# A change to a kernel

A Trainium2 kernel in Tile. Each change is traced through the code before it is run; then its result is given, and at the end why.

## The inputs

From the reference program:

~~~python
kernel_name = 'mk_conv_seq_d2_conv_nchw64_a5f704'
~~~

The reference program's inputs, by name, type and shape:

~~~text
x: float32 [8, 64, 64, 64]
L0_conv_wq: float32 [64, 64]
L0_conv_bq: float32 [64]
L0_conv_wk: float32 [64, 64]
L0_conv_bk: float32 [64]
L0_conv_wv: float32 [64, 64]
L0_conv_bv: float32 [64]
L1_conv_move1: float32 [1, 64, 1, 1]
L1_conv_w1: float32 [64, 64, 1, 1]
L1_conv_cb1: float32 [64]
L1_conv_gamma1: float32 [64]
L1_conv_beta1: float32 [64]
L1_conv_rm1: float32 [64]
L1_conv_rv1: float32 [64]
L1_conv_move3: float32 [1, 64, 1, 1]
L1_conv_w3: float32 [64, 64, 3, 3]
L1_conv_cb3: float32 [64]
L1_conv_gamma3: float32 [64]
L1_conv_beta3: float32 [64]
L1_conv_rm3: float32 [64]
L1_conv_rv3: float32 [64]
L1_conv_move5: float32 [1, 64, 1, 1]
L1_conv_w5: float32 [64, 64, 5, 5]
L1_conv_cb5: float32 [64]
L1_conv_gamma5: float32 [64]
L1_conv_beta5: float32 [64]
L1_conv_rm5: float32 [64]
L1_conv_rv5: float32 [64]
L1_conv_gw: float32 [64, 16]
L1_conv_gb: float32 [64]
~~~

## The kernel

This version passes the check below. Parts that the changes do not touch are left out, as marked.

~~~python
from contextlib import ExitStack
import concourse.bass as bass
import concourse.tile as tile
from concourse import mybir
from concourse._compat import with_exitstack
from concourse.masks import make_identity
F32 = mybir.dt.float32
BF16 = mybir.dt.bfloat16
I32 = mybir.dt.int32
AF = mybir.ActivationFunctionType
ALU = mybir.AluOpType
AX = mybir.AxisListType
PSUM = bass.MemoryType.PSUM
P = 128
C = 64
HH = 64
N = HH * HH
KS = (1, 3, 5)
QB = 512
NQ = N // QB
NK = N // P
ROWS = QB // HH
SPLIT = [slice(0, 224), slice(224, QB)]
H = C
BN_EPS = 1e-5
TAPS = [[(r, c) for r in range(k) for c in range(k)] for k in KS]
FIRST = [0, 1, 10, 35]
DRAM_TILES = (5, 11, 17, 23)
# ... lines 29 to 34 stand in the diff
    n_pairs = x.shape[0] * x.shape[1] // P
    xf = x.rearrange("b c h w -> (b c) (h w)")
    of = out.rearrange("b c h w -> (b c) (h w)")
    img = [slice(0, C), slice(C, P)]
    cp = ctx.enter_context(tc.tile_pool(name="const", bufs=1))
    xp = ctx.enter_context(tc.tile_pool(name="xp", bufs=2))
    bp = ctx.enter_context(tc.tile_pool(name="blocks", bufs=10))
    ep = ctx.enter_context(tc.tile_pool(name="ep", bufs=5))
    fp = ctx.enter_context(tc.tile_pool(name="fp", bufs=1))
    sm = ctx.enter_context(tc.tile_pool(name="small", bufs=2))
    dp = ctx.enter_context(tc.tile_pool(name="dram", bufs=2, space=bass.MemoryType.DRAM))
    ps_s = ctx.enter_context(tc.tile_pool(name="ps_s", bufs=2, space=PSUM))
    ps_a = ctx.enter_context(tc.tile_pool(name="ps_a", bufs=1, space=PSUM))
    ps_m = ctx.enter_context(tc.tile_pool(name="ps_m", bufs=2, space=PSUM))
    def m_tile(name):
        return ps_m.tile([P, QB], F32, tag="m", name=name)
    def x_tile(name):
        return xp.tile([P, N], F32, tag="x", name=f"x_{name}")
    def load_x(name, rows, queues=(nc.sync,)):
        xt = x_tile(name)
        for c in range(4):
            cols = bass.ts(c, N // 4)
            queues[c % len(queues)].dma_start(out=xt[:, cols], in_=xf[rows, cols])
        return xt
    wqv_s = cp.tile([P, P + 21], F32, tag="wqv", name="wqv_s")
    wq_s, vec = wqv_s[:, 0:P], wqv_s[:, P:]
    wk_s = cp.tile([P, P], F32, tag="wk", name="wk_s")
    wv_s = cp.tile([P, P], F32, tag="wv", name="wv_s")
    gw_s = cp.tile([P, P], F32, tag="gw", name="gw_s")
    w_all = xp.tile([P, 35 * C], F32, tag="x", name="w_all")
    w_tap = xp.tile([P, FIRST[3], C], F32, tag="v", name="w_tap")
    nc.scalar.dma_start(out=wqv_s, in_=wqv)
    nc.sync.dma_start(out=wk_s, in_=wk)
    xt = load_x("0", slice(0, P), (nc.sync, nc.scalar, nc.sync, nc.sync))
    nc.sync.dma_start(out=wv_s, in_=wv)
    taps = [slice(0, C), slice(C, 10 * C), slice(10 * C, 35 * C)]
    def load_weights():
        nc.vector.memset(w_all[:, 0:1], 0.0)
        for n in (0, 1, 2):
            for h in range(2):
                nc.sync.dma_start(
                    out=w_all[img[h], taps[n]], in_=(w1, w3, w5)[n].rearrange("o i a b -> o (i a b)")
                )
        for h in range(2):
            nc.sync.dma_start(out=w_tap[img[h]], in_=wtap)
        nc.sync.dma_start(out=gw_s, in_=gw)
    move, cb, gamma = vec[:, 0:3], vec[:, 3:6], vec[:, 6:9]
    beta, rm, rv = vec[:, 9:12], vec[:, 12:15], vec[:, 15:18]
    bq_s, bv_s, gb_s = vec[:, 18:19], vec[:, 19:20], vec[:, 20:21]
    ones = cp.tile([P, P], F32, tag="ones", name="ones")
    nc.vector.memset(ones, 1.0)
    ident = cp.tile([P, P], F32, tag="ident", name="ident")
    make_identity(nc, ident)
    wu = cp.tile([P, P], F32, tag="wu", name="wu")
    nc.gpsimd.memset(wu, 0.0)
    rec = cp.tile([P, 8], F32, tag="rec", name="rec")
    fit = cp.tile([P, 2, n_pairs * (NQ + 1) + 1], F32, tag="fit", name="fit")
    lim = cp.tile([P, 3], F32, tag="lim", name="lim")
    nc.vector.memset(lim[:, 0:1], -LOW)
    nc.vector.memset(lim[:, 1:2], HIGH)
    wt = cp.tile([P, FIRST[3], C], BF16, tag="wt", name="wt")
    wc = {
        k: cp.tile([P, k + 3, k * C], BF16, tag=f"wc{k}", name=f"wc{k}") for k in KS[1:]
    }
    pads = [k // 2 for k in KS]
    W3, W5 = HH + 2, HH + 4
    sy = [[]] + [
        [
            cp.tile([P, HH + k - 1, HH + k - 1], BF16, tag=f"s{k}", name=f"s{k}")
        ]
        for k in KS[1:]
    ]
    for t, pad in [(t, pad) for ts, pad in zip(sy, pads) for t in ts]:
        nc.gpsimd.memset(t[:, 0:pad, :], 0.0)
        nc.gpsimd.memset(t[:, HH + pad :, :], 0.0)
        nc.gpsimd.memset(t[:, pad : HH + pad, 0:pad], 0.0)
        nc.gpsimd.memset(t[:, pad : HH + pad, HH + pad :], 0.0)
    mm = cp.tile([P, P], F32, tag="mm", name="mm")
    kb = cp.tile([P, 1], F32, tag="kb", name="kb")
    bv2 = cp.tile([P, 1], F32, tag="bv2", name="bv2")
    ngb = cp.tile([P, 1], F32, tag="ngb", name="ngb")
    inv = cp.tile([P, 3], F32, tag="inv", name="inv")
    def warm(n):
        t = m_tile("warm")
        for _ in range(n):
            nc.tensor.matmul(t[:, 0:P], ones, ones, start=True, stop=True)
    def projection():
        t = m_tile("mm_p")
        nc.tensor.matmul(t[:, 0:P], wq_s, wk_s, start=True, stop=True)
        nc.vector.tensor_copy(mm, t[:, 0:P])
    def key_bias():
        t = m_tile("kb_p")
        nc.tensor.matmul(t[:, 0:1], wk_s, bq_s, start=True, stop=True)
        nc.vector.tensor_copy(kb, t[:, 0:1])
    def vectors():
        nc.vector.tensor_scalar(inv, rv, BN_EPS, None, ALU.add)
        nc.vector.tensor_scalar(bv2, bv_s, 2.0, None, ALU.mult)
        nc.vector.tensor_scalar(ngb, gb_s, -1.0, None, ALU.mult)
        nc.scalar.activation(inv, inv, AF.Sqrt)
        nc.scalar.activation(lim[:, 2:3], ones[:, 0:1], AF.Exp)
    sf = cp.tile([P, 3], F32, tag="sf", name="sf")
    nm = cp.tile([P, 3], F32, tag="nm", name="nm")
    def weight_mean(n):
        one = slice(n, n + 1)
        nc.vector.tensor_reduce(nm[:, one], w_all[:, taps[n]], AX.X, ALU.add, negate=True)
        nc.vector.tensor_scalar(nm[:, one], nm[:, one], 1.0 / (C * KS[n] ** 2), None, ALU.mult)
    def weight_scale(n):
        one = slice(n, n + 1)
        nc.vector.tensor_reduce(
            sf[:, one], w_all[:, taps[n]], AX.X, ALU.add, apply_absolute_value=True
# ... lines 145 to 150 left out
    def norms():
        nc.vector.reciprocal(inv, inv)
# ... lines 153 to 159 left out
        nc.vector.tensor_reduce(shift, sh3, AX.X, ALU.add)
    diag = cp.tile([C, 3, C], F32, tag="diag", name="diag")
    nmb = cp.tile([P, 3, C], F32, tag="nmb", name="nmb")
    def mean_rows():
        for n in range(3):
            nc.vector.tensor_scalar(diag[:, n, :], ident[0:C, 0:C], nm[0:C, n : n + 1], None, ALU.mult)
    def mean_rows_out():
        pm = m_tile("nmb_p")
        nc.tensor.matmul(
            pm[:, 0 : 3 * C], ones[0:C, :], diag.rearrange("p n c -> p (n c)"), start=True, stop=True
        )
        nc.vector.tensor_copy(nmb, pm[:, 0 : 3 * C].rearrange("p (n c) -> p n c", c=C))
    def centre(n):
        ws = w_tap[:, FIRST[n] : FIRST[n + 1], :]
        nc.vector.tensor_tensor(
            ws, ws, nmb[:, n : n + 1, :].broadcast_to([P, len(TAPS[n]), C]), ALU.add
# ... lines 176 to 181 left out
        at = FIRST[k // 2] + k * r
# ... lines 183 to 211 left out
    class Pair:
        def __init__(self, name, xt):
            self.name, self.x = name, xt
            self.dma = nc.sync.dma_start
            self.xs = sm.tile([P, 8], F32, tag="xs", name=f"xs_{name}")
# ... lines 217 to 219 left out
        def tile(self, pool, tag, i, shape=(P, QB), dtype=F32):
            return pool.tile(list(shape), dtype, tag=tag, name=f"{tag}_{self.name}_{i}")
        def mean_part(self, c, cols, scalar=False):
            if scalar:
                junk = sm.tile([P, N // 4], BF16, tag="cl", name=f"mean_{self.name}_{c}")
                nc.scalar.activation(
                    junk[:, 0 : cols.stop - cols.start],
                    self.x[:, cols],
                    AF.Identity,
                    accum_out=self.xs[:, c : c + 1],
                )
            else:
                nc.vector.tensor_reduce(self.xs[:, c : c + 1], self.x[:, cols], AX.X, ALU.add)
        def mean_sum(self, parts=4):
            self.xm = self.tile(sm, "xm", 0, (P, 1))
            nc.vector.tensor_reduce(self.xm, self.xs[:, 0:parts], AX.X, ALU.add)
        def mean_scores(self):
            self.pm = m_tile(f"pm_{self.name}")
            for b in range(2):
                nc.tensor.matmul(
                    self.pm[img[b], 0:1], mm[img[b], img[b]], self.xm[img[b]], start=True, stop=True
                )
        def mean_scores_out(self):
            self.mx = self.tile(sm, "mx", 0, (P, 1))
            nc.vector.tensor_scalar(self.mx, self.pm[:, 0:1], 1.0 / N, None, ALU.mult)
        def minus_mean_scores(self):
            self.nmx = self.tile(sm, "nmx", 0, (P, 1))
            nc.vector.tensor_scalar(self.nmx, self.pm[:, 0:1], -1.0 / N, None, ALU.mult)
        def value_tiles(self):
            self.v = self.tile(xp, "v", 0, (P, NK, P))
            wx = self.wx = self.tile(sm, "wx", 0, (P, C + 2))
            for b in range(2):
                nc.vector.tensor_copy(wx[img[b], 0:C], wv_s[img[b], img[b]])
        def value_weights(self, tiles=True):
            if tiles:
                self.value_tiles()
            else:
                nc.vector.tensor_scalar(
                    self.wx[:, C + 1 : C + 2], self.pm[:, 0:1], -1.0 / (8 * N), None, ALU.mult
                )
            nc.vector.tensor_tensor(self.wx[:, C : C + 1], self.mx, kb, ALU.add)
        def early_queries(self, qb):
            q = self.q[qb] = self.tile(sm, "q", qb)
            nc.vector.tensor_copy(q[img[0]], self.pq[0][img[0]])
            nc.scalar.copy(q[img[1]], self.pq[1][img[1]])
        def early_values(self):
            pv = self.pv = acc_banks(f"pv_{self.name}_e")
            for i in range(4):
                for h in range(2):
                    for b in range(2):
                        nc.tensor.matmul(
                            pv[b][img[h], i * C : (i + 1) * C],
                            self.x[img[b], bass.ds(i * P + h * H, H)],
                            self.wx[img[b], 0:C],
                            start=True,
                            stop=True,
                        )
        def early_values_out(self):
            for b in range(2):
                nc.scalar.copy(
                    self.v[:, 0:4, img[b]], self.pv[b][:, 0 : 4 * C].rearrange("p (t c) -> p t c", c=C)
                )
        def early_columns(self, i0):
            if i0 == 0:
                self.add = self.tile(sm, "add", 0, (P, 2, 4, 2))
            pb = misc_banks(f"pb_{self.name}_e{i0}")
            for i in range(2):
                for h in range(2):
                    for b in range(2):
                        nc.tensor.matmul(
                            pb[b][img[h], 2 * i : 2 * i + 2],
                            self.x[img[b], bass.ds((i0 + i) * P + h * H, H)],
                            self.wx[img[b], C : C + 2],
                            start=True,
                            stop=True,
                        )
            for b in range(2):
                nc.vector.tensor_copy(
                    self.add[:, b, i0 : i0 + 2], pb[b][:, 0:4].rearrange("p (t c) -> p t c", c=2)
                )
        def early_exponentials(self, ps, j):
            e = ep.tile([P, 2, QB], F32, tag="e", name=f"e_{self.name}_e{j}")
            for b in range(2):
                nc.scalar.activation(
                    e[:, b, :], ps[:, b, :], AF.Exp, scale=1.0 / 8.0, bias=self.add[:, b, j, 1:2]
                )
            return e
        def early_unary(self):
            self.eu = self.tile(sm, "eu", 0, (P, 2, NK))
            nc.scalar.activation(self.eu[:, :, 0:4], self.add[:, :, :, 0], AF.Exp)
        def mean_to_queries(self, qb):
# ... lines 311 to 339 stand in the diff
            nc.vector.tensor_tensor(
                tv,
                self.v[:, 4 * g : 4 * g + 4, :].rearrange("p t (b c) -> p b t c", b=2),
                self.eu[:, :, 4 * g : 4 * g + 4].unsqueeze(3).broadcast_to([P, 2, 4, C]),
                ALU.mult,
            )
            if g == 0:
                self.vu = t
            else:
                if g == 1:
                    old, self.vu = self.vu, self.tile(fp, "vu", 0)
                else:
                    old = self.vu
                nc.vector.tensor_tensor(self.vu, old, t, ALU.add)
        def unary_sum(self):
            for w in (2 * P, P):
                nc.vector.tensor_tensor(
                    self.vu[:, 0:w], self.vu[:, 0:w], self.vu[:, w : 2 * w], ALU.add
# ... lines 358 to 376 stand in the diff
            for b in range(2):
                nc.vector.tensor_scalar(wu[img[b], img[b]], ones[img[b], 0:C], u[img[b]], None, ALU.mult)
            us = self.tile(sm, "us", 0, (P, NQ))
            ux = self.tile(sm, "ux", 0, (P, NQ))
            um = self.tile(sm, "um", 0, (P, NQ))
            def logits(nb, again):
                pu = m_tile(f"pu_{self.name}_{nb}_{again}")
                nc.tensor.matmul(pu, wu, self.x[:, bass.ts(nb, QB)], start=True, stop=True)
                return pu
            for nb in range(NQ):
                nc.vector.tensor_reduce(um[:, nb : nb + 1], logits(nb, 0), AX.X, ALU.max)
            top = self.tile(sm, "top", 0, (P, 1))
            nc.vector.tensor_reduce(top, um, AX.X, ALU.max, negate=True)
            for nb in range(NQ):
                one = slice(nb, nb + 1)
                eu = self.tile(sm, "cl", f"e{nb}")
                nc.scalar.activation(eu, logits(nb, 1), AF.Exp, bias=top, accum_out=us[:, one])
                nc.vector.scalar_tensor_tensor(
                    eu, eu, 1.0, self.x[:, bass.ts(nb, QB)], ALU.mult, ALU.mult, accum_out=ux[:, one]
                )
            su = self.tile(sm, "su", 1, (P, 1))
            xu = self.tile(sm, "xu", 0, (P, 1))
            nc.vector.tensor_reduce(su, us, AX.X, ALU.add)
            nc.vector.tensor_reduce(xu, ux, AX.X, ALU.add)
            nc.vector.reciprocal(su, su)
            nc.vector.tensor_tensor(xu, xu, su, ALU.mult)
            po = m_tile(f"pw_{self.name}")
            nc.tensor.matmul(po[:, 0:1], wv_s, xu, start=True, stop=True)
            self.ou = self.tile(sm, "ou", 0, (P, 1))
            nc.vector.tensor_tensor(self.ou, po[:, 0:1], bv2, ALU.add)
        def check(self, r, i, sides=(0, 1)):
            w = r.shape[-1]
            for side in sides:
                if w <= 8:
                    junk = self.tile(sm, "ck", f"{i}_{side}", (P, 8), BF16)
                else:
                    junk = self.tile(fp, "rc", f"ck_{i}_{side}", dtype=BF16)
                nc.scalar.activation(
                    junk[:, 0:w],
                    r,
                    AF.Sign,
                    bias=lim[:, side : side + 1],
                    scale=1.0 - 2.0 * side,
                    accum_out=fit[:, side, i : i + 1],
                )
        def query_tiles(self, qb, two=None):
            self.pq = (two or misc_banks)(f"pq_{self.name}_{qb}")
        def queries(self, qb, b):
            nc.tensor.matmul(
                self.pq[b][img[b], :],
                mm[img[b], img[b]],
                self.x[img[b], bass.ts(qb, QB)],
                start=True,
                stop=True,
            )
        def queries_out(self, qb):
            q = self.q[qb] = self.tile(sm, "q", qb)
            nc.vector.tensor_scalar(q[img[0]], self.pq[0][img[0]], self.mx[img[0]], None, ALU.subtract)
            nc.scalar.activation(q[img[1]], self.pq[1][img[1]], AF.Identity, bias=self.nmx[img[1]])
        def copy_x(self, qb, row):
            self.xc = self.tile(fp, "xc", qb, (P, SPLIT[1].stop - SPLIT[1].start))
            for b in range(2):
                c = SPLIT[1 - b]
                nc.sync.dma_start(
                    out=self.xc[img[1 - b], 0 : c.stop - c.start],
                    in_=xf[row + b * C : row + b * C + C, qb * QB + c.start : qb * QB + c.stop],
                )
        def split_queries(self, qb, b, h):
            c = SPLIT[h]
            w = c.stop - c.start
            data = self.x[img[b], bass.ts(qb, QB)][:, c] if h == b else self.xc[img[h], 0:w]
            nc.tensor.matmul(
                self.pq[h][img[b], 0:w], mm[img[h], img[h]], data, start=True, stop=True
            )
        def split_queries_out(self, qb):
            q = self.q[qb] = self.tile(sm, "q", qb)
            data = [self.pq[h][:, 0 : c.stop - c.start] for h, c in enumerate(SPLIT)]
            nc.vector.tensor_scalar(q[:, SPLIT[0]], data[0], self.mx, None, ALU.subtract)
            nc.scalar.activation(q[:, SPLIT[1]], data[1], AF.Identity, bias=self.nmx)
        def scores(self, qb, j, neg=None, part=(slice(0, QB), 1), exp=True):
            cols, n = part
            w = cols.stop - cols.start
            name = f"{self.name}_{qb}_{cols.start}_{j}"
            ps = ps_s.tile([P, 2, QB], F32, tag="s", name=f"ps_{name}")
# ... lines 461 to 472 left out
            if neg is not None:
                for b in range(2):
                    nc.tensor.matmul(ps[:, b, :], ones[img[b], :], neg[img[b], :], start=False, stop=True)
            e = ep.tile([P, 2, QB], F32, tag="e", name=f"e_{name}")[:, :, 0 : n * w]
            nc.scalar.activation(e, ps[:, :, 0 : n * w], AF.Exp, scale=1.0 / 8.0)
            return e
        def weighted(self, qb, j, e, part=(slice(0, QB), 1)):
            cols, n = part
            w = cols.stop - cols.start
            if j == 0:
                self.acc[qb] = acc_banks(f"acc_{self.name}_{qb}_{cols.start}")
            for t in range(n * j, n * j + n):
                at = (t - n * j) * w
                for b in range(2):
                    for h in range(2):
                        nc.tensor.matmul(
# ... lines 489 to 492 left out
                            stop=(t == NK - 1),
                        )
        def summed(self, qb, j, e, dram=False, begin=nc.vector):
# ... lines 496 to 499 left out
            elif j == 1:
                self.es[qb] = self.tile(sm, "es", qb, (P, 2, QB))[:, :, 0 : e.shape[-1]]
# ... lines 502 to 504 left out
        def weighted_out(self, qb, cols=slice(0, QB)):
# ... lines 506 to 508 left out
            nc.scalar.copy(self.o[qb][0][:, cols], acc[0][:, 0:w])
# ... lines 510 to 536 left out
        def fold_last(self, qb):
            t = self.parts[:, 0, :]
            nc.vector.tensor_reduce(
                rec, t.rearrange("p (k i) -> p k i", i=32), AX.X, ALU.add
            )
            nc.vector.reciprocal(rec, rec)
            nc.vector.transpose(out=self.rc, in_=rec.unsqueeze(2).broadcast_to([P, 8, 32]))
        def spread(self, qb):
# ... lines 545 to 547 left out
            for b in range(2):
                nc.sync.dma_start(
                    out=self.r[qb][img[b], :],
                    in_=rows[2 * b : 2 * b + 2, :].rearrange("s c -> (s c)").unsqueeze(0).broadcast_to([C, QB]),
# ... lines 552 to 559 left out
        def sums_wide(self, qb, part=(slice(0, QB), 1), more=None):
            cols, n = part
            w = cols.stop - cols.start
            sums = m_tile(f"su_{self.name}_{qb}_{cols.start}")
# ... lines 564 to 567 left out
            for i, e in enumerate(data):
                for b in range(2):
                    nc.tensor.matmul(
                        sums[img[b], 0:w],
                        ones[:, 0:C],
# ... lines 573 to 577 left out
        def reciprocals_wide(self, qb, cols):
            if cols.start == 0:
                self.r[qb] = self.tile(fp, "r", qb)
            for a in range(cols.start, cols.stop, P):
                c = slice(a, min(a + P, cols.stop))
                sums, at = self.sums_p
                nc.vector.reciprocal(self.r[qb][:, c], sums[:, c.start - at : c.stop - at])
# ... lines 585 to 589 left out
        def finish(self, qb, cols=slice(0, QB)):
            x2 = self.x2[qb][:, cols]
            nc.vector.tensor_tensor(x2, x2, self.r[qb][:, cols], ALU.mult)
            nc.vector.scalar_tensor_tensor(
                x2, x2, self.ou, self.x[:, bass.ts(qb, QB)][:, cols], ALU.add, ALU.add
            )
        def added_out(self, qb, cols):
            acc, w = self.acc.pop(qb), cols.stop - cols.start
            o = self.o[qb][0][:, cols]
            nc.scalar.copy(o, acc[0][:, 0:w])
            nc.vector.tensor_tensor(self.x2[qb][:, cols], o, acc[1][:, 0:w], ALU.add)
        def check_block(self, qb, side):
            self.check(rec, int(self.name) * NQ + qb, (side,))
        def join_blocks(self):
            y = [self.tile(sm, "cl", f"j{p}", (P, 2 * QB), BF16) for p in (P, C)]
            self.joint = y, self.tile(sm, "es", "j", (P, 2 * QB))
            for i in range(2):
                cols = bass.ts(i, QB)
                self.y1[NQ - 2 + i] = [t[:, cols] for t in y]
                self.s[NQ - 2 + i] = self.joint[1][:, cols]
        def signs(self, qb, r0=0, r1=ROWS, copy=None):
            if qb not in self.y1:
                self.y1[qb] = [
                    sm.tile([p, QB], BF16, tag=f"y{p}", bufs=4, name=f"y{p}_{self.name}_{qb}")
# ... lines 614 to 617 left out
            (copy or self.dma)(out=y[1][img[0], cols], in_=y[0][img[1], cols])
# ... lines 619 to 629 left out
        def begin_lines(self):
            t, at, self.lines = self.tile(fp, "vu", "lines", (P, 2 * QB), BF16), 0, []
# ... lines 632 to 637 left out
        def row_sums(self, n, y0, y1):
# ... lines 639 to 645 left out
            with nc.allow_low_precision(reason="sums of 64 signs"):
                nc.vector.tensor_reduce(out[:, :, pad], src[:, :, pad : pad + HH], AX.X, ALU.add)
            for d in range(1, pad + 1):
                if d == 1:
                    old = out[:, :, pad : pad + 1].broadcast_to([P, nr, 2])
# ... lines 651 to 658 left out
        def gate_lines(self):
            n_rows = N // HH - L0
            self.zl = m_tile(f"zl_{self.name}")
# ... lines 662 to 672 left out
        def gate_lines_out(self):
            n_rows = N // HH - L0
            self.gl = self.tile(sm, "mx", "gl", (P, 1))
            z = self.zl[:, 0 : 3 * n_rows].rearrange("p (k r) -> p k r", k=3)
            junk = self.tile(fp, "xc", "gl", (P, 3, n_rows))
            nc.vector.scalar_tensor_tensor(
                junk, z, 1.0, scale.unsqueeze(2).broadcast_to([P, 3, n_rows]), ALU.mult, ALU.mult, accum_out=self.gl
# ... lines 680 to 692 left out
        def combine(self, k, y, d, f, t):
            tt, stt = nc.vector.tensor_tensor, nc.vector.scalar_tensor_tensor
            w = HH + k - 1
            def pairs(rows, r):
# ... lines 697 to 710 left out
            if k == 5:
# ... lines 712 to 715 left out
                def first():
                    tt(f[:, 0], pairs(d, 1), pairs(d4, 3), ALU.subtract)
                    tt(f[:, 1], pairs(d4, 1), pairs(d, 3), ALU.subtract)
                    tt(f[:, 2], pairs(d4, 1), pairs(d4, 3), ALU.subtract)
                def second():
                    stt(f[:, 2], pairs(y, 3), -9.0, f[:, 2], ALU.mult, ALU.add)
                    tt(f[:, 3], pairs(d4, 0), pairs(d4, 4), ALU.add)
                def third():
                    stt(ends(f), pairs(d, 2), -17.0, f[:, 3], ALU.mult, ALU.add)
# ... lines 725 to 732 left out
            def differences():
                tt(d[:, 0:8, :], y[:, 0:8, :], y[:, 2:10, :], ALU.subtract)
                stt(f[:, 0], pairs(y, 1), -4.0, pairs(y, 3), ALU.mult, ALU.add)
                plus_minus(0, one(0, 1), None, one(0, 0))
            def last():
                a = pairs(d, 1)
# ... lines 739 to 742 left out
                stt(ends(f), pairs(d, 0), 4.0, pairs(d, 2), ALU.mult, ALU.subtract)
# ... lines 744 to 750 left out
        def rows3(self, qb):
            y = sy[1][0][:, qb * ROWS : qb * ROWS + 10, :]
            rows = self.tile(fp, "o0", f"d3_{qb}", (P, 14, W3), BF16)
            f = rows[:, 10:14, :].rearrange("p (q f) w -> p q (f w)", q=2).unsqueeze(1)
# ... lines 755 to 790 left out
        def sum_tile(self, qb):
            return bp.tile([P, QB], F32, tag="sb", bufs=9, name=f"sb_{self.name}_{qb}")
        def gap_column(self):
            if self.gap is None:
                self.gap, self.n_gaps = self.tile(sm, "gap", 0, (P, 2 * NQ)), 0
# ... lines 796 to 800 left out
        def hold(self, z, i, n, by, vector=False):
            if self.t is None:
                tile_ = self.tile(fp, "pt", 0, (P, 14, 2 * HH))
                self.t = tile_[:, 0:8, :]
                self.pairs = tile_[:, 8:14, :].rearrange("p (k q) (i w) -> p k q i w", q=2, i=2)
# ... lines 806 to 813 left out
        def sums_of_pairs(self):
            t = self.t.rearrange("p (k s) (q w) -> p k s q w", s=2, w=HH)
            for r, op in enumerate((ALU.add, ALU.subtract)):
                nc.vector.tensor_tensor(
                    self.pairs[:, :, :, r, :], t[:, 0:3, 0], t[:, 0:3, 1], op
                )
        def odd_powers(self):
            for n, by in ((1, 2.0), (2, 0.5)):
                d = self.pairs[:, n, :, 1, :]
# ... lines 823 to 831 left out
        def add_pair(self, qb, n):
            sv = self.s[qb].rearrange("p (q i r) -> p q i r", q=2, i=2)
            x = self.pairs[:, n].rearrange("p q i w -> p q (i w)")
            for i, by in enumerate(((-4.0, -4.0), (1.0, 4.0), (1.0, 0.25))[n]):
                gap = dict(accum_out=self.gap_column()) if n == 2 else {}
# ... lines 837 to 858 left out
        def convs_out(self, rows, z, n):
            r0, nr, _ = rows
# ... lines 861 to 870 left out
            for h in range(len(z[n])):
                gap = dict(accum_out=self.gap_column()) if n == 2 and h == 1 else {}
# ... lines 873 to 906 left out
        def gate_mean(self):
            self.ga, self.gl = self.tile(sm, "ga", 0, (P, 1)), None
            nc.vector.tensor_reduce(self.ga, self.gap[:, 0 : self.n_gaps], AX.X, ALU.add)
# ... lines 910 to 913 left out
        def gate_logits(self):
            self.pg = m_tile(f"pg_{self.name}")
# ... lines 916 to 928 left out
        def gate_out(self):
            self.gt = self.tile(sm, "gt", 0, (P, 1))
            nc.scalar.activation(self.gt, self.pg[:, 0:1], AF.Exp, bias=ngb, scale=-1.0 / N)
            nc.vector.tensor_scalar(self.gt, self.gt, 1.0, None, ALU.add)
            nc.vector.reciprocal(self.gt, self.gt)
# ... lines 934 to 939 left out
    def mix(q, c, one=None, two=None):
        seqs = {}
        for b in range(2):
            own, copy = [], []
            if q is not None:
                own += ["q", None, None, None]
            if c is not None:
                t1, t3, t5 = [[(n, i) for i in range(KS[n] ** 2)] for n in range(3)]
                half0, half1 = (own, copy) if b == 0 else (copy, own)
# ... lines 949 to 953 left out
            seqs[b, b], seqs[b, 1 - b] = own, copy
        if c is not None:
            p, rows = c
            z, name = {}, f"{p.name}_{rows[0]}"
# ... lines 958 to 965 left out
        for at in range(max(len(seq) for seq in seqs.values())):
            for (b, h), seq in sorted(seqs.items(), key=lambda item: (item[0][0] != item[0][1], item[0])):
# ... lines 968 to 974 left out
                if n not in z:
                    z[n] = (one_bank, one, two)[n](f"z{n}_{name}")[0 : max(n, 1)]
# ... lines 977 to 985 left out
    def mix_rows(q, c):
# ... lines 987 to 990 left out
        if c is not None:
            p, (r0, _, y) = c
# ... lines 993 to 1009 left out
        for _, h, b, (n, i, _) in order:
            if n == ("q",):
                q[0].split_queries(q[1], b, h)
            elif n == (1,):
                if left[n] == 2:
                    p.z1 = m_tile(f"z{p.name}_{qb}_1")
                p.conv_tap((r0, ROWS, y), [[p.z1]], b, 0, 0, 0, True, True)
            else:
                if banks5 is None:
                    banks5 = score_banks(f"z{p.name}_{qb}_5")
                if n[0] == 3:
                    if acc is None:
                        acc = acc_banks(f"z{p.name}_{qb}_3")
                    z = acc[n[1] // 4][:, bass.ts(n[1] % 4, 2 * HH)]
                elif n[1] in (4, 5):
                    z = banks5[0][:, bass.ts(n[1] - 4, 2 * HH)]
                elif n[1] < 4:
                    z = banks5[1][:, bass.ts(n[1], 2 * HH)]
                else:
                    if ends is None:
                        ends = m_tile(f"z{p.name}_{qb}_5e")
                    z = ends[:, bass.ts(n[1] - 6, 2 * HH)]
                p.row_product(z, b, *n, i)
            left[n] -= 1
            if left[n] > 0:
                continue
            if n == ("q",):
                q[0].split_queries_out(q[1])
            elif n == (3, 5):
                p.hold(acc[1][:, 0 : 4 * HH], 6, 2, 0, True)
            elif n == (5, 3):
                p.hold(banks5[0][:, 0 : 4 * HH], 4, 2, 2)
            elif n == (3, 3):
                p.hold(acc[0], 0, 4, 0)
        if c is not None:
            p.join(ends[:, 0 : 4 * HH], 6, 2)
            p.join(banks5[1], 0, 4)
    def one_bank(name):
        return [m_tile(name)]
    def banks(pool, tag):
        def two(name):
            t = pool.tile([P, 2, QB], F32, tag=tag, name=name)
            return [t[:, 0, :], t[:, 1, :]]
        return two
    quarters = [slice(c * N // 4, (c + 1) * N // 4) for c in range(4)]
    score_banks = banks(ps_s, "s")
    def score_tiles(name):
        return [ps_s.tile([P, 2, QB], F32, tag="s", name=f"{name}_{h}")[:, 0, :] for h in range(2)]
    def acc_banks(name):
        return [ps_a.tile([P, QB], F32, tag=f"acc{h}", name=f"{name}_{h}") for h in range(2)]
    def misc_banks(name):
        return [m_tile(f"{name}_{h}") for h in range(2)]
    def rows_of(pr):
        return slice(pr * P, (pr + 1) * P)
    def attend(pairs, early):
        pending = None
        n_blocks = n_pairs * NQ
        def block(g):
            return pairs[g // NQ], g % NQ
        def rows(g):
            return pairs[g // NQ], pairs[g // NQ].rows(g % NQ)
        def plan(g):
            at = {}
            def put(i, f, *a):
                at.setdefault(i, []).append((f, a))
            pr, qb = divmod(g, NQ)
            def nx():
                return pairs[pr + 1]
            if g >= 1:
                p, b = block(g - 1)
                put(0, p.weighted_out, b)
                put(0, p.send, b)
                put(0, p.gather, b)
            def both():
                q = block(g + 1) if g + 1 < n_blocks else None
                mix_rows(q, rows(g - 3) if g >= 3 else None)
            if g >= 1:
                put(0, both)
            if qb == 4 and pr + 1 < n_pairs:
                put(1, lambda: nx().mean_scores())
                put(1, lambda: nx().mean_scores_out())
# ... lines 1091 to 1098 stand in the diff
                p3, b3 = block(g - 3)
                put(1, p3.begin_rows, b3)
                put(2, p3.sums_of_pairs)
                put(3, p3.odd_powers)
                put(3, p3.end_products, b3)
                put(4, p3.add_pair, b3, 0)
                put(8, p3.add_pair, b3, 1)
                put(9, p3.add_pair, b3, 2)
            if g >= 1:
                put(5, p.fold_first, b)
                put(6, p.fold, b)
                put(7, p.fold_last, b)
                put(8, p.spread, b)
                put(9, p.check_block, b, 0)
                put(11, p.check_block, b, 1)
                last = g == n_blocks - 1
                put(11 if last else 13, p.added, b)
                put(13 if last else 15, p.finish, b)
                put(15 if last else 16, p.signs_wide, b, 2)
                put(16 if last else 18, p.signs_wide, b, 1)
                put(17 if last else 20, p.signs, b)
            if g + 2 < n_blocks:
                put(2, lambda: block(g + 2)[0].copy_x(block(g + 2)[1], (g + 2) // NQ * P))
            if 2 <= g < n_blocks - 1:
                p2, b2 = block(g - 2)
                for i in range(5):
                    put(18 + i, p2.row_step, b2, 5, i)
                put(22, p2.row_copies, 5)
                for i in range(2):
                    put(23 + i, p2.row_step, b2, 3, i)
                put(24, p2.row_copies, 3)
            if g == n_blocks - 4:
                put(14, p.copy_tile)
            if g == n_blocks - 2:
                put(22, p.begin_lines)
                put(24, p.row_sums, 2, L0 - pads[2], 48)
                put(26, p.row_sums, 1, L0 - pads[1], 48)
            if qb == 2 and pr >= 1:
                put(11, pairs[pr - 1].gate_mean)
                put(13, pairs[pr - 1].gate)
            if qb in (2, 3) and pr >= 1:
                for i in range(NQ // 2):
                    put((15, 12)[qb - 2] + 4 * i, pairs[pr - 1].store, NQ // 2 * (qb - 2) + i, rows_of(pr - 1))
            if g == 0:
                for i in range(NQ):
                    if i > 0:
                        put(4 * i - 1, pairs[0].values, i)
                    put(4 * i + 1, pairs[0].unary_part, i)
                put(31, pairs[0].unary_sum)
                for i, n in enumerate((2, 1, 0)):
                    put(8 + 8 * i, weight_mean, n)
                    put(12 + 8 * i, weight_scale, n)
                put(28, mean_rows)
            if g == 1:
                for i, n in enumerate((2, 1, 0)):
                    put(7 + 3 * i, centre, n)
                    put(8 + 3 * i, weight_signs, n)
                for i, f in enumerate(weight_combinations(5) + weight_combinations(3)):
                    put(17 + 2 * i, f)
            if g == 2:
                put(10, norms)
            if pr + 1 < n_pairs:
                if qb == 2:
                    def begin():
                        pairs[pr + 1] = Pair(str(pr + 1), x_tile(str(pr + 1)))
                    def load(cols):
                        nc.sync.dma_start(out=nx().x[:, cols], in_=xf[rows_of(pr + 1), cols])
                    put(1, begin)
                    for c in range(8):
                        put(9 + 2 * c, load, bass.ts(c, N // 8))
                if qb == 3:
                    for c in range(8):
                        cols = slice(c * QB, (c + 1) * QB)
                        put(14 + 2 * c, lambda c=c, cols=cols: nx().mean_part(c, cols, True))
                    put(30, lambda: nx().mean_sum(8))
                if qb >= 4:
                    for h in range(2):
                        i = 2 * (qb - 4) + h
                        put(14 + 8 * h, lambda i=i: nx().values(i))
                        put(17 + 8 * h, lambda i=i: nx().unary_part(i))
                    if qb == NQ - 1:
                        put(28, lambda: nx().unary_sum())
            if g == n_blocks - 1:
                put(1, pairs[-1].join_blocks)
            return at
        def plan_last():
            at, (first, _) = {}, PARTS
            for i, steps in plan(n_blocks - 1).items():
                at[i * QB // first[0].stop] = steps
            def put(i, f, *a):
                at.setdefault(i, []).append((f, a))
            p, b = pairs[-1], NQ - 1
# ... lines 1191 to 1196 left out
            put(NK, p.weighted_out, b, cols)
            put(NK + 1, p.added, b, cols)
            put(NK + 1, p.sums_wide, b, first)
            put(NK + 1, p.reciprocals_wide, b, cols)
            put(NK + 2, p.finish, b, cols)
            put(NK + 3, lambda: p.check(p.r[b][:, cols], n_blocks - 1))
            put(NK + 4, p.signs_wide, b, 2, 0, r1)
            put(NK + 5, p.signs_wide, b, 1, 0, r1)
            put(NK + 6, p.signs, b, 0, r1)
            return at
        for g in range(n_blocks):
            pr, qb = divmod(g, NQ)
            last = g == n_blocks - 1
            at = plan_last() if last else plan(g)
            p = pairs[pr]
            parts = PARTS if last else ((slice(0, QB), 1),)
            steps = [(part, j) for part in parts for j in range(NK // part[1])]
# ... lines 1214 to 1225 left out
        p, b = pairs[-1], NQ - 1
# ... lines 1227 to 1236 left out
        halves = p.rows(NQ - 3), p.joint_rows(0, ROWS)
        one, three, five, out1, add = p.last_rows(halves, z1, z3, z5)
# ... lines 1239 to 1248 left out
        for side in range(2):
            p.check(p.r[b][:, cols], n_pairs * (NQ + 1), (side,))
# ... lines 1251 to 1255 left out
        nb_ = sm.tile([P, 1], F32, tag="nb", name="nb")
        nc.vector.tensor_reduce(nb_, fit, AX.XY, ALU.add)
        nc.vector.tensor_scalar(nb_, nb_, n_pairs * (16.0 * NQ + 2.0) - 16.0 + 2 * QB, None, ALU.is_equal)
# ... lines 1259 to 1273 left out
        pb = m_tile("pb")
        nc.tensor.matmul(pb[:, 0:1], ones, nb_, start=True, stop=True)
        run(five[6:])
        add(1, 1)
        good = sm.tile([P, 1], I32, tag="good", name="good")
        nc.vector.tensor_copy(good, pb[:, 0:1])
        p.gate_out()
        by = sm.tile([P, 1], F32, tag="nb", name="by")
        nc.vector.tensor_tensor(by, scale[:, 2:3], p.gt, ALU.mult)
        for i in range(NQ - 3):
            p.store(i, rows_p, parts=2 if i == 0 else 1)
        for h in range(2):
            add(2, h)
            p.store(NQ - 3 + h, rows_p)
        w = QB // 2
        _, z3 = (ps_s.tile([P, 2, QB], F32, tag="s", name=f"z{p.name}_{n}") for n in ("none", "7_3"))
        z1, z5 = m_tile(f"z{p.name}_7_1"), acc_banks(f"z{p.name}_7_5")
# ... lines 1291 to 1293 left out
        _, three, five, _, add = p.last_rows(halves, None, [z3[:, h, 0:w] for h in range(2)], [z[:, 0:w] for z in z5])
        run(three)
        run(five)
        s = p.s[NQ - 1]
# ... lines 1298 to 1300 left out
        nc.vector.scalar_tensor_tensor(s, s, p.gt, p.x2[NQ - 1], ALU.mult, ALU.add)
# ... lines 1302 to 1341 left out
    with tc.If(n_good < P):
        neg = fp.tile([P, QB], F32, tag="t5", name="neg")
        nc.vector.memset(neg, 0.0)
        with tc.For_i(0, n_pairs * P, P) as row:
# ... lines 1346 to 1356 left out
            for g in range(NQ):
                p.values(g, unary=False)
            for qb in range(NQ):
                mix((p, qb), None)
                for h in range(QB // P):
                    part = sm.tile([P, 2, NQ], F32, tag="part", name=f"part_{qb}_{h}")
                    for kb_ in range(NQ):
                        ps = ps_s.tile([P, 2, QB], F32, tag="s", name=f"px_{qb}_{h}_{kb_}")
# ... lines 1365 to 1372 left out
                        nc.vector.tensor_reduce(part[:, :, kb_], ps, AX.X, ALU.max)
                    nm = sm.tile([P, 2], F32, tag="nmx", name=f"nmx_{qb}_{h}")
                    nc.vector.tensor_reduce(nm, part, AX.X, ALU.max, negate=True)
                    pn = m_tile(f"pn_{qb}_{h}")
                    for b in range(2):
                        nc.tensor.matmul(
                            pn[C * b : C * b + 1, 0:P], nm[:, b : b + 1], ident, start=True, stop=True
# ... lines 1380 to 1383 left out
                for j in range(NK):
# ... lines 1385 to 1393 left out
            for qb in range(NQ):
                for n in (1, 2):
                    p.signs_wide(qb, n)
            for qb in range(NQ):
# ... lines 1398 to 1401 left out
            for qb in range(NQ):
# ... lines 1403 to 1452 left out
~~~

## The check

Each version is built for the chip and then run in the instruction-level simulator with its race detector on. The run must end, and the outputs must be finite and agree with the reference within bounds. A version can fail by a data race, a semaphore race, a deadlock, NaN or inf, wrong values, a read of memory that it has not written, or a refusal by the build. The simulator fills memory that was never written with NaN and refuses most reads of bytes that still belong to an earlier tile. Tile gives a tile its slot at its first write; tiles of one tag take their slots in the order in which the code first writes them, while other ready work may be reordered; a deadlock over slots is found when the kernel is built.

## Change 1, to the kernel above

~~~diff
--- before.py
+++ after.py
@@ -29,6 +29,7 @@
 L0 = 40
 PARTS = ((slice(0, 384), 1), (slice(384, QB), 4))
 LOW, HIGH = 1e-20, 1e20
+W_PO = P + 2
 @with_exitstack
 def conv_seq_kernel(ctx, tc, x, wqv, wk, wv, w1, w3, w5, wtap, gw, out):
     nc = tc.nc
@@ -311,29 +312,25 @@
             q = self.q[qb]
             nc.vector.tensor_scalar(q, q, self.mx, None, ALU.subtract)
         def values(self, g, unary=True):
-            pv = ps_s.tile([P, 2, QB], F32, tag="s", name=f"pv_{self.name}_{g}")
+            pv = misc_banks(f"pv_{self.name}_{g}")
             w = C + 1
             for i in range(4):
                 for h in range(2):
                     for b in range(2):
                         nc.tensor.matmul(
-                            pv[img[h], b, i * w : (i + 1) * w],
+                            pv[b][img[h], i * w : (i + 1) * w],
                             self.x[img[b], bass.ds((4 * g + i) * P + h * H, H)],
                             self.wx[img[b], 0:w],
                             start=True,
                             stop=True,
                         )
-            pvv = pv[:, :, 0 : 4 * w].rearrange("p b (t c) -> p b t c", c=w)
-            nc.scalar.copy(
-                self.v[:, 4 * g : 4 * g + 4, :].rearrange("p t (b c) -> p b t c", b=2),
-                pvv[:, :, :, 0:C],
-            )
-            if unary:
-                if g == 0:
-                    self.eu = self.tile(sm, "eu", 0, (P, 2, NK))
-                nc.scalar.activation(
-                    self.eu[:, :, 4 * g : 4 * g + 4], pvv[:, :, :, C], AF.Exp
-                )
+            pvv = [t[:, 0 : 4 * w].rearrange("p (t c) -> p t c", c=w) for t in pv]
+            if unary and g == 0:
+                self.eu = self.tile(sm, "eu", 0, (P, 2, NK))
+            for b in range(2):
+                nc.scalar.copy(self.v[:, 4 * g : 4 * g + 4, img[b]], pvv[b][:, :, 0:C])
+                if unary:
+                    nc.scalar.activation(self.eu[:, b, 4 * g : 4 * g + 4], pvv[b][:, :, C], AF.Exp)
         def unary_part(self, g):
             t = self.tile(sm, "cl", g)
             tv = t.rearrange("p (t b c) -> p b t c", b=2, c=C)
@@ -358,19 +355,27 @@
                 )
             nc.vector.tensor_reduce(self.vu[:, P : P + 2], self.eu, AX.X, ALU.add)
         def unary_end(self):
-            self.po = m_tile(f"po_{self.name}")
-            nc.tensor.matmul(self.po[:, 0 : P + 2], ones, self.vu[:, 0 : P + 2], start=True, stop=True)
+            self.po = misc_banks(f"po_{self.name}")
+            for h in range(2):
+                for b in range(2):
+                    nc.tensor.matmul(
+                        self.po[h][img[b], 0:W_PO], ones[img[h], 0:C], self.vu[img[h], 0:W_PO], start=True, stop=True
+                    )
         def unary_out(self):
-            po = self.po
-            su, raw = (self.tile(sm, n, 0, (P, 1)) for n in ("su", "raw"))
+            po, junk = self.po, self.tile(sm, "cl", "o")[:, 0:P]
+            su, raw, s2 = (self.tile(sm, n, 0, (P, w)) for n, w in (("su", 1), ("raw", 2), ("s2", 2)))
+            for h in range(2):
+                nc.vector.scalar_tensor_tensor(
+                    junk, po[h][:, 0:P], 1.0, ident, ALU.mult, ALU.mult, accum_out=raw[:, h : h + 1]
+                )
+            nc.vector.tensor_copy(s2, po[0][:, P:W_PO])
+            nc.vector.tensor_tensor(s2, s2, po[1][:, P:W_PO], ALU.add)
             for b in range(2):
-                nc.vector.reciprocal(su[img[b]], po[img[b], P + b : P + b + 1])
+                nc.vector.reciprocal(su[img[b]], s2[img[b], b : b + 1])
             self.check(su, n_pairs * NQ + int(self.name))
-            nc.vector.scalar_tensor_tensor(
-                self.tile(sm, "cl", "o")[:, 0:P], po[:, 0:P], 1.0, ident, ALU.mult, ALU.mult, accum_out=raw
-            )
             self.ou = self.tile(sm, "ou", 0, (P, 1))
-            nc.vector.scalar_tensor_tensor(self.ou, raw, su, bv2, ALU.mult, ALU.add)
+            nc.vector.scalar_tensor_tensor(self.ou, raw[:, 0:1], su, bv2, ALU.mult, ALU.add)
+            nc.vector.scalar_tensor_tensor(self.ou, raw[:, 1:2], su, self.ou, ALU.mult, ALU.add)
         def shifted_unary(self):
             u = self.tile(sm, "u", 0, (P, 1))
             nc.vector.tensor_tensor(u, self.mx, kb, ALU.add)
@@ -1091,8 +1096,8 @@
                 put(1, lambda: nx().minus_mean_scores())
                 put(2, lambda: nx().value_weights())
             if qb == 0 and pr >= 1 or g == 1:
-                put(1 if pr else 3, pairs[g // NQ].unary_end)
-                put(1 if pr else 3, pairs[g // NQ].unary_out)
+                put(2 if pr else 3, pairs[g // NQ].unary_end)
+                put(2 if pr else 3, pairs[g // NQ].unary_out)
             if g == 1:
                 put(5, mean_rows_out)
             if g >= 3:
~~~

### Trace

1. The hunks in order.
- `W_PO = P + 2`: a new constant, 130.
- `values`: `pv` moves from one two-bank tile of `ps_s` (tag "s") to two one-bank tiles of `ps_m` (tag "m", `bufs=2`). The copy and the Exp are split per image `b`.
- `unary_end`: `self.po` becomes two "m" tiles; one 128-row matmul becomes four with 64 rows and 64 output partitions.
- `unary_out`: new `sm` tiles `raw` [P,2] and `s2` [P,2], a `junk` view of tag "cl", sums over the two halves.
- `plan`: for `pr >= 1`, `unary_end` and `unary_out` move from step 1 to step 2; pair 0 stays at step 3 of `g == 1`.

2. Space. PSUM: `ps_s` 2 slots x 2 banks = 4, `ps_a` tags acc0 and acc1 = 2, `ps_m` 2 slots x 1 bank = 2, total 8. The change adds no tag there. SBUF gains `s2` and a wider `raw`, a few bytes per slot, too little to sum.

3. Matmuls of `values`. With `w = 65`, `i = 0` writes columns 0:65, `i = 3` writes 195:260, inside 512. The row tile is `img[b]` (`self.x[img[b], ...]`, `self.wx[img[b], 0:w]`) and the bank is `pv[b]`, so row tile 0 writes only `pv[0]` and row tile 64 only `pv[1]`. The Trainium skill, "PSUM — Partial Sum Buffer", says different row tiles may not write one bank at once, while column tiles on disjoint partitions may. Each bank here sees one row tile and two column tiles `img[h]`. All have `start=True, stop=True`, so nothing accumulates and cleared bits cost no data.

4. Evacuation of `values`. `self.v[:, 4g:4g+4, img[b]]` is [128,4,64] and `pvv[b][:, :, 0:C]` is [128,4,64]. The old view `"p t (b c) -> p b t c"` put image `b` in columns `b*64:(b+1)*64`, which is `img[b]`. `self.eu[:, b, 4g:4g+4]` is [128,4], as is `pvv[b][:, :, C]`. For `g = 7`: tiles 28:32 of `NK = 32`, and x columns up to 31*128 + 64 + 64 = 4096. Both readers are ScalarE and read columns below 260 that step 3 wrote on all 128 partitions. `self.eu` is still created at `g == 0` before its first write.

5. Can `values` deadlock on the two "m" slots? It needs both at once: `pv[0]` and `pv[1]` are written alternately. An earlier "m" tile whose reader comes later in the code and depends on `values` would close a cycle.
- `g == 0`: `values(i)` at steps 3, 7, ..., 27. `both` is put only for `g >= 1`. The "m" tiles of `early_columns` are read inside that function.
- `qb >= 4`: `values` at steps 14 and 22. `pm` is written at step 1 of `qb == 4` and last read by `value_weights` at step 2. Among the "m" tiles in `mix_rows` are `p.z1` and `ends`; `ends` is read by `p.join(ends[:, 0 : 4 * HH], 6, 2)` at step 0.
- `gate` runs at `qb == 2`, where `values` is not put.
The reader of `p.z1` is left out, as are the bodies of `fold_first` and `fold` (steps 5 and 6). Printed steps after 14 are `finish`, `signs_wide`, `signs`, `row_step`, `row_copies`; the named product steps for block `g - 3` end at step 9.

6. The fallback call `p.values(g, unary=False)` precedes `mix` and the `pn` tiles; its two tiles are written and read within the call. The lines before it (1346 to 1356) are left out. `shifted_unary` reads each of its "m" tiles before it returns.

7. Matmuls of `unary_end`. For `h = 0, b = 1`: lhsT `ones[0:64, 0:64]`, rhs `vu[0:64, 0:130]`, out `po[0][64:128, 0:130]`. For `h = 1, b = 0`: lhsT `ones[64:128, 0:64]`, rhs `vu[64:128, 0:130]`, out `po[1][0:64, 0:130]`. Both operands start on the same partition, and bank `po[h]` is written by row tile `h` only. Every partition of `po[h]` holds the column sums of `vu` over half `h`. Columns 0:128 of `vu` come from the folds in `unary_sum`, 128:130 from `tensor_reduce(self.vu[:, P : P + 2], self.eu, ...)`.

8. Arithmetic of `unary_out`. The old `po[p, c]` was the sum over 128 partitions, equal to `po[0][p, c] + po[1][p, c]`. `raw[p, h] = po[h][p, p]` through `ident`. `s2` is the total of columns 128:130, and `su[img[b]] = 1 / s2[img[b], b]`, the old value. `ou = raw0*su + bv2`, then `raw1*su + ou`, which is `(raw0 + raw1)*su + bv2`. Only rounding order differs.

9. Does the second `accum_out` carry the first sum? The two calls write different columns, `raw[:, 0:1]` and `raw[:, 1:2]`. The Trainium skill describes the accumulator read as a second instruction but does not say how the accumulator is reset. In this kernel `shifted_unary` and `add_pair` write one column per call and add the columns afterwards with `tensor_reduce`, which is only right when each call yields its own sum.

10. Operand legality. Each VectorE op has at most one PSUM input: `po[h]` with `ident`, `s2` with `po[1]`. The last line has `raw[:, 1:2]` and `self.ou` in SBUF, both from partition 0, with `su` an fp32 pointer scalar. `ou` is in place at identical addresses. `junk` is written twice by VectorE, a write-after-write that Tile tracks. The partition-sliced reciprocals have input and output on the same `img[b]`.

11. Slots for `unary_end`, which now needs two "m" slots. At `g = 1`, step 3: `both` at step 0 has `c = None`, so no `z1` or `ends`; `mean_rows_out` comes at step 5. At `g = 8`: step 0 writes `z1` and `ends`, step 1 runs `p3.begin_rows`, and `unary_end` is at step 2. `ends` is already read. With one slot needed, the old position at step 1 ran ahead of `begin_rows`, since it is put first. If `begin_rows` reads `z1`, step 2 follows it. The body of `begin_rows` is left out. A later reader such as `end_products` at step 3 belongs to pair `pr - 1` and uses no printed result of `unary_out`.

12. Is `self.ou` ready in time? `finish` for block `g - 1` reads `self.ou` of that block's pair. For pair 1 the first read is at `g = 9`, step 15; for pair 0 at `g = 1`, step 15, after step 3. The `fit` column `n_pairs * NQ + int(self.name)` is unchanged. In the rotation of tag "cl" `junk` has no reader, so its slot frees after the second write.

13. Weighing. Shapes, banks, row tiles and sums agree with the old result, and every new read has a printed writer. The riskiest new access is the two-slot claim on tag "m" in `unary_end` at `g = 8`; `put(2 if pr else 3, ...)` places it behind `begin_rows`, and `p.join(ends...)` frees the other slot. A slot deadlock at build remains possible through lines left out, but no printed line shows one. The version is expected to pass.

Verdict before the run: it passes the check (chance of passing: 80 in 100).

### Result

The version passed the check.

## Why change 1 passed

A near version failed with a data race:

~~~text
PsumBankConflict: PSUM bank conflict (core 0): PE WRITE(po_0_919) and the earlier PE WRITE(po_0_919) both use PSUM bank 6, partitions 0-31, and nothing orders them: the earlier instruction is PE instruction #456 and engine PE is only synchronized with PE instructions through #443. PSUM collision: two Tensor Engine matmuls from different row tiles (stationary operands at SBUF partitions 0 and 64, tiling mode 64x64) write the same PSUM bank quadrant (partitions 0-63 and 0-63) without ordering. The PE array runs different row tiles of one tiling mode concurrently; on trn2 this is NRT error 1004 (PSUM_COLLISION) at 4 or more fp32 columns per matmul and silently wrong sums at 1-2 columns.
[cut]
~~~

From that version to this one (the hunks that bear on the fault; one other is left out):

~~~diff
--- before.py
+++ after.py
@@ -356,23 +356,25 @@
             nc.vector.tensor_reduce(self.vu[:, P : P + 2], self.eu, AX.X, ALU.add)
         def unary_end(self):
-            self.po = m_tile(f"po_{self.name}")[:, 0 : 2 * W_PO].rearrange("p (h w) -> p h w", h=2)
+            self.po = misc_banks(f"po_{self.name}")
             for h in range(2):
                 for b in range(2):
                     nc.tensor.matmul(
-                        self.po[img[b], h, :], ones[img[h], 0:C], self.vu[img[h], 0:W_PO], start=True, stop=True
+                        self.po[h][img[b], 0:W_PO], ones[img[h], 0:C], self.vu[img[h], 0:W_PO], start=True, stop=True
                     )
         def unary_out(self):
-            po = self.po
-            su, raw = (self.tile(sm, n, 0, (P, 1)) for n in ("su", "raw"))
+            po, junk = self.po, self.tile(sm, "cl", "o")[:, 0:P]
+            su, raw, s2 = (self.tile(sm, n, 0, (P, w)) for n, w in (("su", 1), ("raw", 2), ("s2", 2)))
+            for h in range(2):
+                nc.vector.scalar_tensor_tensor(
+                    junk, po[h][:, 0:P], 1.0, ident, ALU.mult, ALU.mult, accum_out=raw[:, h : h + 1]
+                )
+            nc.vector.tensor_copy(s2, po[0][:, P:W_PO])
+            nc.vector.tensor_tensor(s2, s2, po[1][:, P:W_PO], ALU.add)
             for b in range(2):
-                nc.vector.tensor_reduce(su[img[b]], po[img[b], :, P + b], AX.X, ALU.add)
-            nc.vector.reciprocal(su, su)
+                nc.vector.reciprocal(su[img[b]], s2[img[b], b : b + 1])
             self.check(su, n_pairs * NQ + int(self.name))
-            junk = self.tile(sm, "cl", "o")[:, 0 : 2 * P].rearrange("p (h w) -> p h w", h=2)
-            nc.vector.scalar_tensor_tensor(
-                junk, po[:, :, 0:P], 1.0, ident.unsqueeze(1).broadcast_to([P, 2, P]), ALU.mult, ALU.mult, accum_out=raw
-            )
             self.ou = self.tile(sm, "ou", 0, (P, 1))
-            nc.vector.scalar_tensor_tensor(self.ou, raw, su, bv2, ALU.mult, ALU.add)
+            nc.vector.scalar_tensor_tensor(self.ou, raw[:, 0:1], su, bv2, ALU.mult, ALU.add)
+            nc.vector.scalar_tensor_tensor(self.ou, raw[:, 1:2], su, self.ou, ALU.mult, ALU.add)
         def shifted_unary(self):
             u = self.tile(sm, "u", 0, (P, 1))
~~~

The change could most easily have broken in `unary_end`, where one 128-row matmul becomes four 64-row ones. The stationary operand `ones[img[h], 0:C]` starts at SBUF partition 0 for `h = 0` and at 64 for `h = 1`, which are two row tiles. The rule comes from the Trainium skill, "PSUM — Partial Sum Buffer": different row tiles may not write one bank at the same time, while column tiles on disjoint partitions may. The message states the first half of it, for a bank quadrant.

`self.po = misc_banks(...)` with the output `self.po[h][img[b], 0:W_PO]` keeps it right: bank `h` is written by row tile `h` only.

The near version had one tile, `m_tile(...)[:, 0 : 2 * W_PO]`, 260 columns in one bank, written as `self.po[img[b], h, :]`. For `b = 0`, `h = 0` and `h = 1` both write partitions 0-63, in columns 0:130 and 130:260. That matches the message: `po_0_919` twice, bank 6, stationary operands at partitions 0 and 64, output partitions 0-63 and 0-63. Disjoint columns did not separate them. At 130 columns the message's figures mean error 1004 on trn2 (not run on a chip). The original kernel was safe with one tile because its single matmul used all of `ones`.

Whether moving the steps from 1 to 2 is needed for the second slot: not run.

The trace in hindsight. One detail of step 5 is false: `value_weights` at step 2 is called with its default `tiles=True` and does not read `pm`, whose last printed reader is `minus_mean_scores` at step 1. The slot frees earlier than stated, so the conclusion stands. Step 5's list of printed steps after 14 also omits `unary_part` and `unary_sum`, which use no "m" tile. Step 7 decided it: "bank `po[h]` is written by row tile `h` only", with the rule cited in step 3, which also clears `values`. Step 13 ranked the two-slot claim on tag "m" as the riskiest access; the near run failed on the bank sharing instead.

Steps 5, 6 and 11 rested on left-out lines (the reader of `p.z1`, where `mix_rows` makes its query tiles, `fold_first`, `fold`, `begin_rows`, the start of the fallback), and step 9 inferred the accumulator's behaviour from other calls. The build settles that no slot deadlock exists. The agreeing outputs settle step 9 for the simulator only. No run shows whether the fallback branch of step 6 executed.

To carry over. When a 128-row matmul is split into 64-row halves whose stationary operands start at partitions 0 and 64, check that halves writing the same partitions do not share a PSUM bank without a wait or an explicit drain between them, for example by giving each half its own PSUM tile; different columns of one bank on the same partitions still collide. Then check that the pool tag has slots for both tiles at that point.
